# A change to a kernel

A Trainium2 kernel in Tile. Each change is traced through the code before it is run; then its result is given, and at the end why.

## The inputs

The reference program's inputs, by name, type and shape:

~~~text
x: float32 [4, 256, 64, 64]
L0_conv_smooth_w: float32 [256, 256, 3, 3]
L0_conv_smooth_b: float32 [256]
L0_conv_gn1_w: float32 [256]
L0_conv_gn1_b: float32 [256]
L0_conv_g_w: float32 [128, 256]
L0_conv_g_b: float32 [128]
L0_conv_theta_w: float32 [128, 256]
L0_conv_theta_b: float32 [128]
L0_conv_phi_w: float32 [128, 256]
L0_conv_phi_b: float32 [128]
L0_conv_w_w: float32 [256, 128]
L0_conv_w_b: float32 [256]
L0_conv_gn2_w: float32 [256]
L0_conv_gn2_b: float32 [256]
L1_conv_g_norm: float32 [1, 256, 1, 1]
L1_conv_w_qkv: float32 [384, 256]
L1_conv_w_out: float32 [256, 128]
L1_conv_b_out: float32 [256]
L1_conv_g_out: float32 [1, 256, 1, 1]
L2_conv_Wd1: float32 [8, 256]
L2_conv_bd1: float32 [8]
L2_conv_Wd2: float32 [2304, 8]
L2_conv_bd2: float32 [2304]
L2_conv_Wp1: float32 [8, 256]
L2_conv_bp1: float32 [8]
L2_conv_Wp2: float32 [65536, 8]
L2_conv_bp2: float32 [65536]
L2_conv_bias: float32 [256]
L3_conv_experts: float32 [4, 256, 256, 1, 1]
L3_conv_w1: float32 [64, 256]
L3_conv_w2: float32 [4, 64]
~~~

## The kernel

This version passes the check below. Parts that the changes do not touch are left out, as marked.

~~~python
from contextlib import ExitStack
import concourse.bass as bass
import concourse.tile as tile
from concourse import mybir
from concourse.masks import make_identity
from concourse._compat import with_exitstack
F32 = mybir.dt.float32
AF = mybir.ActivationFunctionType
ALU = mybir.AluOpType
AX = mybir.AxisListType
P = 128
NH = 2
HW = 64
N = HW * HW
# ... lines 15 to 18 left out
R = 8
# ... lines 20 to 25 left out
IY, IX = HW // MY, HW // MX
# ... lines 27 to 34 left out
class Chain:
# ... lines 36 to 47 left out
    def pending(self):
        while self.due:
# ... lines 50 to 56 left out
    def steps(self):
        credit = 0.0
        for part in (self.layers, self.pending()):
            for n in part:
# ... lines 61 to 68 left out
                while credit >= 1:
# ... lines 70 to 73 left out
def conv_preact_fast(ctx: ExitStack, tc: tile.TileContext, guard, x, wc, wtpg, ww, wqkv, wout, w1cat, wd2,
# ... lines 75 to 197 left out
    def filter_down(rows):
        for h in range(NH):
# ... lines 200 to 202 left out
            elif rows == (5,):
                nc.scalar.copy(u1[:, 5, h], w[2])
            elif rows == (1, 2):
                ends, mid = k4("ends")[:, 0:3 * NH * P], k4("mid")[:, 0:3 * NH * P]
                nc.scalar.mul(mid, w[1], 1 / 6)
                tt(ends, w[0], w[2], ALU.add)
                stt(u1[:, 1, h], ends, -1 / 6, mid, ALU.mult, ALU.subtract)
                stt(u1[:, 2, h], ends, -1 / 6, mid, ALU.mult, ALU.add)
            else:
                far, mid = k4("far")[:, 0:3 * NH * P], k4("mid2")[:, 0:3 * NH * P]
                nc.scalar.mul(far, w[2], 1 / 6)
                nc.scalar.mul(mid, w[1], 1 / 12)
                stt(far, w[0], 1 / 24, far, ALU.mult, ALU.add)
                tt(u1[:, 3, h], far, mid, ALU.add)
                tt(u1[:, 4, h], far, mid, ALU.subtract)
# ... lines 218 to 220 left out
    def filter_across(a):
        ends = u1[:, a].rearrange("p h (j o) -> p h j o", j=3)
        s, mid = (t.rearrange("p (h o) -> p h o", h=NH)
                  for t in (wk.tile([P, 512], F32, tag="inv", name="ends2"), k2("middle") if a == 4 else junk()))
# ... lines 225 to 229 left out
        nc.scalar.mul(mid, ends[:, :, 1], 0.5)
        tt(s, ends[:, :, 0], ends[:, :, 2], ALU.add)
        stt(both[0], s, 0.5, mid, ALU.mult, ALU.add)
        stt(both[1], s, 0.5, mid, ALU.mult, ALU.subtract)
# ... lines 234 to 236 left out
    def filters_across(w):
# ... lines 238 to 244 left out
        for a in range(TY):
            t = loaded[a]
            f = big[:, a % 2, n:n + (TX - 2) * NH * NH * P].rearrange("p (k h o) -> p k h o", k=TX - 2, h=NH)
            first, mid, last = (t[:, :, j, :] for j in range(3))
            for op, *args in ((tt, f[:, 0], first, last, ALU.add), (tt, f[:, 1], f[:, 0], mid, ALU.subtract),
                              (tt, f[:, 0], f[:, 0], mid, ALU.add), (stt, f[:, 2], last, 4.0, first, ALU.mult, ALU.add),
                              (stt, f[:, 3], mid, -2.0, f[:, 2], ALU.mult, ALU.add),
                              (stt, f[:, 2], mid, 2.0, f[:, 2], ALU.mult, ALU.add)):
# ... lines 253 to 364 left out
    def down(a, image, A, T, prior=None):
# ... lines 366 to 372 left out
        if a == 1:
            return [(stt, o[:, h], rows_of(k, h), -4.0, rows_of(k + 2, h), mul, add)
                    for h in range(NH) for o, k in ((A, 2), (T, 1))] + [(tt, A[:, h], A[:, h], T[:, h], add) for h in range(NH)]
        if a == 3:
            return [(tt, o[:, h], rows_of(k + 2, h), rows_of(k, h), sub) for h in range(NH) for o, k in ((A, 2), (T, 1))] + [
                (stt, A[:, h], T[:, h], 2.0, A[:, h], mul, add) for h in range(NH)]
        return [(stt, A[:, h], T[:, h], -2.0 if a == 2 else -4.0, prior[:, h], mul, add) for h in range(NH)]
    def down_plain(a, to, prior=None):
# ... lines 381 to 424 left out
    def joiner(st, factor=None):
# ... lines 426 to 433 left out
        def products(a, k, v, u):
# ... lines 435 to 446 left out
        def joined(a, k, ps):
            for oh in range(NH):
# ... lines 449 to 455 left out
                elif k == 2:
                    tt(even, one[oh], p, ALU.add)
                    tt(odd, one[oh], p, ALU.subtract)
                elif k == 0:
# ... lines 460 to 484 left out
        return products, joined, row_products, rows_joined, operations, stats
    def planar_joiner(st):
# ... lines 487 to 502 left out
        def products(a, pair, v, u):
# ... lines 504 to 515 left out
        def joined(a, pair, ps, end):
# ... lines 517 to 524 left out
            elif not end:
# ... lines 526 to 538 left out
        return products, joined, rows_joined, operations, stats, sums_of, lambda: joined_moments(st, sums, minus)
# ... lines 540 to 575 left out
    def normed_relu(b, st, hops=0):
# ... lines 577 to 583 left out
        def piece(c, h):
            cols = bass.ts(c, CH)
            if b > 0:
                tiles = bass.ts(c, IY // 4)
                for k in range(MY):
                    nc.scalar.activation(
                        image[:, h, tiles, k, :].rearrange("p i (t j) -> p i j t", j=MX),
                        outs[:, h, k].rearrange("p j (i t) -> p i j t", t=IX)[:, tiles], AF.Relu,
# ... lines 592 to 599 left out
    def convolve(w, b, pace):
# ... lines 601 to 607 left out
        products, joined, rows_joined, joining, stats, sums_of, moments = planar_joiner(st)
        rest, begun = [], []
# ... lines 610 to 613 left out
        def some(n):
            for _ in range(min(n, len(rest))):
                op, *args = rest.pop(0)
                op(*args)
                owe(1.22)
        def multiply(a, pair, v, u, after):
            ps = products(a, pair, v, u)
# ... lines 621 to 623 left out
        def join(a, pair, ps):
            dst = joined(a, pair, ps, False)
            owe(1.4)
            if pair == (3, 4):
                if a == 5:
                    some(len(rest))
                w.later(1, lambda: joined(a, pair, ps, True))
                owe(2.7)
            elif pair == (1, 2):
                pass
            elif a == 4:
                for oh in range(NH):
                    rest.extend(joining(a, oh, dst[oh]))
                for j in range(4):
                    w.later(1 + j, lambda: some(3))
# ... lines 639 to 643 left out
            elif a == 2:
                for oh in range(NH):
                    rest.extend(joining(a, oh, dst[oh]))
                for j in range(3):
                    w.later(1 + j, lambda: some(2))
            else:
                some(len(rest))
# ... lines 651 to 679 left out
    def convolve_first(w):
# ... lines 681 to 690 left out
        products, joined, row_products, rows_joined, _, stats = joiner(st)
# ... lines 692 to 707 left out
        last = [(a, k, products(a, k, v, f)) for a, k, v, f in across_all(2, ra)]
        for row, rows in ((3, rc), (4, rb)):
# ... lines 710 to 714 left out
            for i, (a, k, v, f) in enumerate(this):
                if i + 1 < TX1:
                    t = joined(*last[i + 1])
                this[i] = (a, k, products(a, k, v, f))
# ... lines 719 to 721 left out
            last = this
        y3 = row_products(5, ra)
        for i in range(1, TX1):
            t = joined(*last[i])
# ... lines 726 to 731 left out
        for oh in range(NH):
# ... lines 733 to 782 left out
    def attend(b):
# ... lines 784 to 894 left out
        for i in range(NQ * NM):
# ... lines 896 to 911 left out
            elif m == 1:
                tt(tot, probs[i - 1], probs[i], ALU.add)
            elif m > 1:
# ... lines 915 to 1019 left out
    def linear_attention(w, b, big, qT, k4, st, sh, sums):
# ... lines 1021 to 1101 left out
        last = None
        for c in range(NC):
# ... lines 1104 to 1107 left out
            elif b + 2 < B and c % 2 == 0:
# ... lines 1109 to 1115 left out
            if last is not None:
                context(c - 1, *last)
            if c + 1 < NC:
                xt = tokens(rinv, banks)
            last = this
        yield 1
        context(NC - 1, *last)
# ... lines 1123 to 1137 left out
        cmT = k2("cmT")[:, 0:P]
        tt(cmT, pe[:, 0:P], avg32, ALU.mult)
        yield None
        pw = bank("ps_w2")
        nc.tensor.matmul(pw[:, 0:NH * P], cmT, wout_s, start=True, stop=True)
        w2 = k2("w2")[:, 0:NH * P]
        stt(w2, pw[:, 0:NH * P], HD * float(HD) ** -0.5, bo_s, ALU.mult, ALU.add)
        w.settle()
        yield None
        st = stats_tile()
        def outputs(c):
            zr = sp.tile([P, 4], F32, name="zr", bufs=3)
            banks = []
            for s in range(2):
                ps = bank("ps_o").rearrange("p (j o) -> p j o", j=2)
                for j in range(2):
                    nc.tensor.matmul(ps[:, j, :], qT[:, bass.ts(4 * c + 2 * s + j, P)], w2, start=True, stop=True)
                for j in range(2):
                    nc.scalar.activation(junk()[:, 0:NH * P], ps[:, j, :], AF.Square, accum_out=zr[:, 2 * s + j:2 * s + j + 1])
                banks.append(ps)
            return zr, banks
        def root(zr):
            nc.vector.tensor_scalar(zr, zr, 1e-24, None, ALU.max)
            rsqrt(zr, zr)
        def scaled(zr, banks):
            z = k4("z").rearrange("p (j o) -> p j o", j=4)
            if alone:
                for j in range(4):
                    src = banks[j // 2][:, j % 2, :]
                    if j < 3:
                        nc.scalar.activation(z[:, j, :], src, AF.Copy, scale=zr[:, j:j + 1])
                    else:
                        nc.vector.tensor_scalar(z[:, j, :], src, zr[:, j:j + 1], None, ALU.mult)
                return z
            tt(z[:, 0:2, :], banks[0], zr[:, 0:2].unsqueeze(2).to_broadcast([P, 2, NH * P]), ALU.mult)
            for j in (2, 3):
                nc.scalar.activation(z[:, j, :], banks[1][:, j - 2, :], AF.Copy, scale=zr[:, j:j + 1])
            return z
        def added(c, z, halves=range(NH)):
            cols = bass.ts(c, 512)
            for h in halves:
                pt = bank("ps_zt")
                for j in range(4):
                    nc.tensor.transpose(pt[:, bass.ts(j, P)], z[:, j, bass.ts(h, P)], ident)
                stt(big[:, h, cols], pt, gains[:, 1, h:h + 1], big[:, h, cols], ALU.mult, ALU.add)
                nc.vector.bn_stats(st[:, h, c, :], big[:, h, cols])
        if alone:
            this, last = outputs(0), None
            root(this[0])
            for c in range(NC):
                after = outputs(c + 1) if c + 1 < NC else None
                if after is not None:
                    root(after[0])
                z = scaled(*this)
                if last is not None:
                    added(c - 1, last)
                this, last = after, z
                w.settle()
                if c in (2, 4):
                    w.fill(1)
                yield 1
            warm(2)
            added(NC - 1, last)
            w.fill(3)
            return st
        last = None
        for c in range(NC):
            zb = outputs(c)
            root(zb[0])
            yield 0.65
            if last is not None:
                added(c - 1, last)
            last = scaled(*zb)
            w.settle()
            if c in (2, 4):
                w.fill(1)
            yield 0.65
        yield 1
        added(NC - 1, last)
        return st
# ... lines 1218 to 1225 stand in the diff
        while left:
            best = None
            for engine in free:
                ready = []
                for j in left:
                    name, on, us, after, rank, emit, takes, frees = j
                    if on == engine and all(a in ends for a in after) and len(spare) >= takes:
                        at = [ends[a][1] + (0.2 if ends[a][0] != on else 0.0) for a in after]
                        ready.append((max([free[on]] + at + sorted(spare)[:takes]), rank, j))
                if ready:
                    first = min(r[0] for r in ready)
                    pick = min((r for r in ready if r[0] <= first + 0.05), key=lambda r: r[1])
                    if best is None or pick[0] < best[0]:
                        best = pick
            start, _, (name, on, us, after, rank, emit, takes, frees) = best
            left.remove(best[2])
            emit()
            free[on] = start + us
            ends[name] = on, free[on]
            spare = sorted(spare)[takes:] + [free[on] + 0.1] * len(frees)
    def generated(w, b, big, k4, st, sh, diag):
        if diag is not None:
            diag, diag_all = diag
        if diag is None:
            yield None
        mv, gm, rstd = yield from group_finish(st, avg8, 1e-5, sh, (), (0, 0) if diag is None else (0, 1))
        if diag is not None:
            w.fill(1)
        pivot = sp.tile([P, NH], F32, name="pivot", bufs=1)
        tt(pivot, sh, mv[:, :, 0], ALU.subtract)
        nb = norm_bias(gm, rstd, sh)
        off = sp.tile([P, NH], F32, name="off")
        tt(off, gm, sh, ALU.subtract)
        w1n = sp.tile([P, NH, HP], F32, name="w1n", bufs=1)
        tt(w1n, w1_s, rstd.unsqueeze(2).to_broadcast([P, NH, HP]), ALU.mult)
        hs = sp.tile([HT * HP, NC3], F32, name="hs", bufs=1)
        nc.gpsimd.memset(hs, 0.0)
        yield None
        pb1 = bank("ps_b1")
        for t in range(HT):
            for h in range(NH):
                nc.tensor.matmul(pb1[bass.ts(t, HP), 0:1], w1n[:, h, :], off[:, h:h + 1], start=(h == 0), stop=(h == NH - 1))
        b1n = sp.tile([HT * HP, 1], F32, name="b1n", bufs=1)
        tt(b1n, b1_s, pb1[0:HT * HP, 0:1], ALU.subtract)
        pk = k2("pk")
        nc.sync.dma_start(out=pk, in_=bp2)
        def load_wp2(j):
            t = pool4("wp2").rearrange("p (r o) -> p r o", r=2)
            nc.sync.dma_start(out=t, in_=wp2[:, bass.ts(j, 2), :])
            return t
        if diag is not None:
            slices = [load_wp2(j) for j in range(R // 2)]
        def hidden(g):
            blocks = list(range(g * HT, min((g + 1) * HT, N // 512)))
            ps = bank("ps_h")
            for h in range(NH):
                for t, c in enumerate(blocks):
                    nc.tensor.matmul(ps[bass.ts(t, HP), :], w1n[:, h, :], big[:, h, bass.ts(c, 512)],
                                     start=(h == 0), stop=(h == NH - 1))
            rows = slice(0, len(blocks) * HP)
            nc.scalar.activation(junk()[rows, :], ps[rows, :], AF.Relu, bias=b1n[rows, :], accum_out=hs[rows, g:g + 1])
        for c in range(N // 512):
            if c < NC3:
                hidden(c)
            h, q = c % 2, c // 2
            normed = xin[:, h, bass.ts(q, CH // HW), :], big[:, h, bass.ts(q, CH)].rearrange("p (y x) -> p y x", x=HW)
            if diag is not None and (h == 1 or q > 1):
                nc.vector.tensor_scalar(*normed, rstd[:, h:h + 1], nb[:, h:h + 1], ALU.mult, ALU.add)
            else:
                nc.scalar.activation(*normed, AF.Identity, bias=nb[:, h:h + 1], scale=rstd[:, h:h + 1])
            if c == NC3 and diag is None:
                w.settle()
                w.fill(1)
            yield 0.5
        pooled = sp.tile([HT * HP, 1], F32, name="pooled", bufs=1)
        nc.vector.tensor_reduce(pooled, hs, AX.X, ALU.add)
        pd = sp.tile([HT * HP, 2 * R], F32, name="pd", bufs=1)
        nc.vector.tensor_scalar(pd, same, pooled, 1.0 / N, ALU.mult, ALU.mult)
        yield 1
        ppl = bank("ps_pool")
        nc.tensor.matmul(ppl[:, 0:2 * R], ones[0:HT * HP, :], pd, start=True, stop=True)
        w.fill(3 if diag is None else 1)
# ... lines 1308 to 1318 left out
        if diag is not None:
# ... lines 1320 to 1339 left out
        def pointwise_added(c, res):
# ... lines 1341 to 1343 left out
                                               accum_out=sums[:, 0, oh, c:c + 1])
            def squares():
                for oh in range(NH):
                    nc.scalar.activation(junk(), big[:, oh, cols], AF.Square, bias=pivot[:, oh:oh + 1],
                                         accum_out=sums[:, 1, oh, c:c + 1])
            if diag is None:
                w.later(1, squares)
            else:
                squares()
        def taps(i, some=TAPS, over=slice(0, CH // HW)):
            c, h = PARTS[i]
            dst = dw[i].rearrange("p (y x) -> p y x", x=HW)[:, over, :]
            for ty, tx in some:
                dx = tx - 1
                x0, x1 = max(0, -dx), min(HW, HW - dx)
                k = h * 9 + 3 * ty + tx
                y = c * rows + ty
                stt(dst[:, :, x0:x1], xp[:, h, y + over.start:y + over.stop, x0 + dx:x1 + dx], dk[:, k:k + 1],
                    dst[:, :, x0:x1], ALU.mult, ALU.add)
                yield 0.66
        def mix_kernel(slices, js):
            for j in js:
                stt(pk, slices[j // 2][:, j % 2, :], pb[:, R + j:R + j + 1], pk, ALU.mult, ALU.add)
        dw = {}
        def in_order(mine):
            dw[mine[0]] = centre(mine[0])
            slices = [load_wp2(0), load_wp2(1)]
            for n, i in enumerate(mine):
                if n + 1 < len(mine):
                    dw[mine[n + 1]] = centre(mine[n + 1])
                for wait in taps(i):
                    yield wait * (EASED if n > 1 and b < B - 2 else 1)
                if n == 0:
                    for j in range(R):
                        mix_kernel(slices, [j])
                        if j % 2 == 1 and j // 2 + 2 < R // 2:
                            slices.append(load_wp2(j // 2 + 2))
                        yield 0.35
                c, h = PARTS[i]
                if h == NH - 1:
                    d = [dw[2 * c + h] for h in range(NH)]
                    for s in range(2):
                        w.later(1 + s, lambda c=c, s=s, d=d: pointwise(c, s, d))
            yield 2
            yield from w.pending()
        def halves_of_three():
            yield from w.pending()
            scaled_taps = [diag_rest[:, bass.ts(n, 512)] for n in range(TAP_TILES)]
            tiles, banks, wide = {}, {}, 63 / 64
            jobs, chain = [], []
            def job(name, engine, us, after, rank, emit, takes=0, frees=()):
                jobs.append((name, engine, us, after, rank, emit, takes, frees))
            def pixels(t):
                return t.rearrange("p (y x) -> p y x", x=HW)
            def half_tile(k, h):
                if (k // 2, h) not in tiles:
                    tiles[k // 2, h] = k4("dw")
                return tiles[k // 2, h][:, bass.ts(k % 2, 512)]
            def shifted(k, h, ty, dx):
                x0, x1 = max(0, -dx), min(HW, HW - dx)
                return x0, x1, xp[:, h, k * RB + ty:(k + 1) * RB + ty, x0 + dx:x1 + dx]
            def weight(h, t):
                return dk[:, h * 9 + 3 * t[0] + t[1]:h * 9 + 3 * t[0] + t[1] + 1]
            def middle(k, h, bank_of):
                if bank_of:
                    banks[k, h] = bank("ps_acc")
                nc.scalar.activation(pixels(banks[k, h] if bank_of else half_tile(k, h)), xin[:, h, bass.ts(k, RB), :],
                                     AF.Copy, scale=weight(h, (1, 1)))
            def on_vector(k, h, some):
                acc = banks[k, h]
                for t in some:
                    x0, x1, src = shifted(k, h, t[0], t[1] - 1)
                    to = half_tile(k, h) if t == ENDING[-1] else acc
                    stt(pixels(to)[:, :, x0:x1], src, weight(h, t), pixels(acc)[:, :, x0:x1], ALU.mult, ALU.add)
                if to is not acc:
                    del banks[k, h]
            def scaled_tap(k, h, t, n):
                x0, x1, src = shifted(k, h, t[0], t[1] - 1)
                nc.scalar.activation(pixels(scaled_taps[n])[:, :, x0:x1], src, AF.Copy, scale=weight(h, t))
            def on_pool(k, h, t, n):
# ... lines 1424 to 1436 stand in the diff
                for ty, tx in some:
                    nc.scalar.activation(diag[:, 3 * ty + tx, :], ident, AF.Copy, scale=weight(1, (ty, tx)))
            def mixing(j):
                first, last = j == 0, j == R - 1
                if first:
                    banks["pk"] = bank("ps_pk")
                acc = banks["pk"]
                stt(pk if last else acc, slices[j // 2][:, j % 2, :], pb[:, R + j:R + j + 1], pk if first else acc,
                    ALU.mult, ALU.add)
                if last:
                    del banks["pk"]
            def point(k, oh):
                ps = banks[k, "out", oh] = bank("ps_pw")
                for h in range(NH):
                    nc.tensor.matmul(ps, pk[:, h * NH * P + oh * P:h * NH * P + (oh + 1) * P],
                                     tiles[k // 2, h][:, bass.ts(k % 2, 512)], start=(h == 0), stop=(h == NH - 1))
                if k % 2 == 1 and oh == NH - 1:
                    for h in range(NH):
                        del tiles[k // 2, h]
            def added(k, oh):
                cols = bass.ts(k, 512)
                nc.vector.scalar_tensor_tensor(big[:, oh, cols], banks.pop((k, "out", oh)), 1.0, big[:, oh, cols], ALU.mult,
                                               ALU.add, accum_out=sums[:, 0, oh, k:k + 1])
            def square(k, oh):
                nc.scalar.activation(junk(), big[:, oh, bass.ts(k, 512)], AF.Square, bias=pivot[:, oh:oh + 1],
                                     accum_out=sums[:, 1, oh, k:k + 1])
            for j in range(R):
                job(("mix", j), E.DVE, 0.65, [("mix", j - 1)] if j else [], -5, lambda j=j: mixing(j),
                    j == 0, ["mix"] if j == R - 1 else [])
            for n in range(3):
                job(("diag", n), E.Activation, 0.97, [], -0.85 + 0.25 * n, lambda n=n: diagonals(ALL[3 * n:3 * n + 3]))
            late = len(w.unsettled)
            for n, f in enumerate(w.unsettled):
                job(("late", n), E.Activation, 0.66, [], 4 + 1.5 * n, f, 0, ["late"])
# ... lines 1471 to 1487 stand in the diff
                    job(("qm", x), E.Activation, 0.66, [], rank - 0.9, lambda x=x: middle(*x, False))
                    for i, t in enumerate(ENDING):
                        n = len(chain)
                        job(("qt", x, i), E.Activation, 0.64, [chain[n - TAP_TILES]] if n >= TAP_TILES else [], rank - 0.9 + 0.1 * i,
                            lambda x=x, t=t, n=n: scaled_tap(*x, t, n % TAP_TILES))
                        job(("q", x, i), E.Pool, 1.32, [("qt", x, i), ("qm", x)] + chain[-1:], rank,
                            lambda x=x, t=t, n=n: on_pool(*x, t, n % TAP_TILES))
                        chain.append(("q", x, i))
                    done[x] = ("q", x, 7)
            for k in range(N // 512):
                rank = max(HALVES.index((k, h)) for h in range(NH))
                for oh in range(NH):
                    job(("out", k, oh), E.PE, 1.72, [done[k, h] for h in range(NH)] + [("mix", R - 1)] + [("out", k, 0)] * oh, rank - 0.5,
                        lambda k=k, oh=oh: point(k, oh), 1)
                    job(("sum", k, oh), E.DVE, 0.65, [("out", k, oh)], rank - 1.2, lambda k=k, oh=oh: added(k, oh), 0, ["out"])
                    job(("sq", k, oh), E.Activation, 0.85, [("sum", k, oh)], rank + 1.5, lambda k=k, oh=oh: square(k, oh))
            emit_by_start(jobs, {E.PE: 0.5, E.Activation: 0.1, E.DVE: 0.0, E.Pool: 0.0}, 8 - late)
        if diag is None:
            yield from in_order(range(len(PARTS)))
        else:
            yield from halves_of_three()
        sh2 = sp.tile([P, NH], F32, name="sh2")
        tt(sh2, sh, vec_s[:, V_L2B, :], ALU.add)
        return st, sh2
    def mixed(w, b, big, k4, st, sh, held):
        ex = []
        for j in range(NE // 2):
            ex.append(pool4("ex").rearrange("p (k o) -> p k o", k=2))
            nc.sync.dma_start(out=ex[j], in_=experts[:, bass.ts(j, 2), :])
        alone = held is None and b == B - 1
        if alone:
            w.fill(1)
        mv, gm, rstd = yield from group_finish(st, avg8, 1e-5, sh, (), (0, 1) if alone else (0, 0))
        if alone:
            warm(2)
        off = sp.tile([P, NH], F32, name="off")
        tt(off, gm, sh, ALU.subtract)
        pool = sp.tile([P, NH], F32, name="rpool", bufs=1)
        tt(pool, mv[:, :, 0], gm, ALU.subtract)
        tt(pool, pool, rstd, ALU.mult)
        yield None
        ph = bank("ps_hid")
        for h in range(NH):
            nc.tensor.matmul(ph[0:EH, 0:1], rw1_s[:, h, :], pool[:, h:h + 1], start=(h == 0), stop=(h == NH - 1))
        hid = sp.tile([EH, 1], F32, name="hid", bufs=1)
        nc.vector.tensor_scalar(hid, ph[0:EH, 0:1], 0.0, None, ALU.max)
        hb = k2("hb")[0:EH, 0:P]
        nc.vector.tensor_scalar(hb, ones[0:EH, :], hid, None, ALU.mult)
        yield None
        if alone:
            warm(1)
        pl = bank("ps_log")
        nc.tensor.matmul(pl[:, 0:NE], hb, rw2_s, start=True, stop=True)
        nm = sp.tile([P, 1], F32, name="lnm", bufs=1)
        nc.vector.tensor_reduce(nm, pl[:, 0:NE], AX.X, ALU.max, negate=True)
        al = sp.tile([P, NE], F32, name="al", bufs=1)
        asum = sp.tile([P, 1], F32, name="asum", bufs=1)
        nc.scalar.activation(al, pl[:, 0:NE], AF.Exp, bias=nm, accum_out=asum)
        nc.vector.reciprocal(asum, asum)
        nc.vector.tensor_scalar(al, al, asum, None, ALU.mult)
        w.fill(3)
        scales = sp.tile([P, NH, NE], F32, name="scales", bufs=1)
        for h in range(NH):
            nc.vector.tensor_scalar(scales[:, h, :], al, rstd[:, h:h + 1], None, ALU.mult)
        mix = k2("wm").rearrange("p (h o) -> p h o", h=NH)
        wm = []
        for h in range(NH):
            wm.append(mix[:, h, :] if held is None else filter_tile("wmh")[:, 0, :])
            for j in range(NE):
                e = ex[j // 2].rearrange("p k (h o) -> p k h o", h=NH)[:, j % 2, h, :]
                if j == 0:
                    nc.vector.tensor_scalar(wm[h], e, scales[:, h, 0:1], None, ALU.mult)
                else:
                    stt(wm[h], e, scales[:, h, j:j + 1], wm[h], ALU.mult, ALU.add)
                if j % 2 == 1:
                    yield 0.6
            tt(wm[h][:, bass.ts(h, P)], wm[h][:, bass.ts(h, P)], ident, ALU.add)
        yield 0.5
        b3 = sp.tile([P, NH], F32, name="b3", bufs=1)
        def bias():
# ... lines 1568 to 1603 left out
        for i, (c, oh) in enumerate(pieces):
# ... lines 1605 to 1610 left out
    def tail(b, big, qT, k4=k4, diag=None, xs_in=None, held=None):
        def layers(w):
            st, sh, sums = yield from nonlocal_out(w, b, big, k4, xs_in)
            st = yield from linear_attention(w, b, big, qT, k4, st, sh, sums)
            st, sh = yield from generated(w, b, big, k4, st, sh if sums is None else sh[0], diag)
            if b + 2 < B:
                load_x(b + 2)
            elif b + 2 == B:
# ... lines 1619 to 1639 left out
    E = mybir.EngineType
    with tc.manual_schedule(engines={E.PE, E.Activation, E.DVE, E.Pool, E.SP}):
        run(Chain(convolve_first).steps())
        run(project(first=True))
        for b in range(B - 1):
# ... lines 1645 to 1650 left out
            while next(attention, False):
# ... lines 1652 to 1655 left out
        diag = tpg[:, NH, 0:9 * P].rearrange("p (k q) -> p k q", k=9), tpg[:, NH, :]
        attention = attend(B - 1)
        run(Chain(tail(B - 2, big, qT, held=held), 1.14).steps(), attention)
        end = Chain(tail(B - 1, tpg[:, 0:NH, :], tpg[:, NH, :], in_turns(spare, k4), diag, x_cols), held=held)
        last = end.steps()
        while next(attention, False):
            pass
        next(last)
# ... lines 1664 to 1666 left out
        run(last)
# ... lines 1668 to 1838 left out
        for oh in range(NH):
# ... lines 1840 to 1887 left out
        for oh in range(NH):
# ... lines 1889 to 2132 left out
def _laid_out(i):
    import numpy as np
    def halves(v):
        return v.reshape(NH, P).T
# ... lines 2137 to 2142 left out
    return {
# ... lines 2144 to 2146 left out
        "ww": i["L0_conv_w_w"].T,
        "wqkv": i["L1_conv_w_qkv"].reshape(3 * HID, NH, P).transpose(2, 1, 0),
        "wout": i["L1_conv_w_out"].T,
# ... lines 2150 to 2156 left out
        "rw2": i["L3_conv_w2"].T,
# ... lines 2158 to 2181 left out
~~~

## The check

Each version is built for the chip and then run in the instruction-level simulator with its race detector on. The run must end, and the outputs must be finite and agree with the reference within bounds. A version can fail by a data race, a semaphore race, a deadlock, NaN or inf, wrong values, a read of memory that it has not written, or a refusal by the build. The simulator fills memory that was never written with NaN and refuses most reads of bytes that still belong to an earlier tile. Tile gives a tile its slot at its first write; tiles of one tag take their slots in the order in which the code first writes them, while other ready work may be reordered; a deadlock over slots is found when the kernel is built. The race detector takes semaphore waits and drains, with what follows from them, as order. Queue order serves between TensorE's matmuls and transposes, except in the row-tile case below; on another engine it does not order a compute instruction's write after an earlier compute instruction's read, whatever the distance. It also counts as data races, when nothing orders them, two engines on one PSUM bank and 32-partition quadrant, reads included; two matmuls from different row tiles of one tiling mode into one bank and quadrant; and two Pool instructions in which different Q7 cores both read or both write the same 16 partitions, the cores being counted from each operand's start partition. A wait on an engine's compute instruction covers its earlier compute instructions. Most reads of SBUF or PSUM bytes last written under another tensor's name are refused, padding included.

## Change 1, to the kernel above

~~~diff
--- before.py
+++ after.py
@@ -1218,8 +1218,10 @@
     TAPS = [(i, j) for i in range(3) for j in range(3) if (i, j) != (1, 1)]
     ENDING = [t for t in TAPS if t[1] != 1] + [(0, 1), (2, 1)]
     ALL = [(1, 1)] + ENDING
-    SHARES = ("VQQVQVQQ", "TTVTVTVV")
-    HALVES = [(1, 0)] + [(k, h) for k in range(N // 512) for h in range(NH) if (k, h) != (1, 0)]
+    ON_POOL = ((0, 0), (1, 1), (2, 0), (4, 1), (6, 0))
+    ON_TENSOR = {(0, 1): 1, (3, 1): 7, (5, 1): 9, (6, 1): 9, (7, 1): 9}
+    HALVES = [(0, 0), (3, 0), (1, 0), (3, 1), (7, 0), (5, 0), (0, 1), (6, 0), (6, 1), (2, 1), (2, 0), (4, 0), (1, 1), (5, 1),
+              (7, 1), (4, 1)]
     TAP_TILES = 5
     def emit_by_start(jobs, free, banks):
         ends, spare, left = {}, [0.0] * banks, list(jobs)
@@ -1424,13 +1426,13 @@
                 x0, x1, _ = shifted(k, h, t[0], t[1] - 1)
                 acc = pixels(half_tile(k, h))[:, :, x0:x1]
                 nc.gpsimd.tensor_tensor(acc, acc, pixels(scaled_taps[n])[:, :, x0:x1], ALU.add)
-            def on_tensor(k, h, some):
+            def on_tensor(k, h, some, last):
                 if some[0] == ALL[0]:
                     banks[k, h] = bank("ps_dw")
                 for t in some:
                     x0, x1, src = shifted(k, h, t[0], t[1] - 1)
                     nc.tensor.matmul(pixels(banks[k, h])[:, :, x0:x1], diag[:, 3 * t[0] + t[1], :], src,
-                                     start=(t == ALL[0]), stop=(t == ALL[-1]))
+                                     start=(t == ALL[0]), stop=(t == last))
             def taken(k, h):
                 nc.scalar.copy(half_tile(k, h), banks.pop((k, h)))
             def diagonals(some):
@@ -1471,17 +1473,27 @@
             w.unsettled = []
             done = {}
             for rank, (k, h) in enumerate(HALVES):
-                x, whose = (k, h), SHARES[h][k]
-                if whose == "V":
-                    job(("mid", x), E.Activation, 0.66, [], rank - 1.5, lambda x=x: middle(*x, True), 1)
-                    for i in range(4):
-                        job(("v", x, i), E.DVE, 1.4, [("v", x, i - 1) if i else ("mid", x)], rank,
-                            lambda x=x, i=i: on_vector(*x, ENDING[2 * i:2 * i + 2]), 0, ["v"] if i == 3 else [])
-                    done[x] = ("v", x, 3)
-                elif whose == "T":
+                x = (k, h)
+                products = ON_TENSOR.get(x, 0)
+                if x not in ON_POOL and products < 9:
+                    if products:
+                        last = ("t", x, 0)
+                        job(last, E.PE, 0.857 * products, [("diag", i) for i in range(-(-products // 3))], rank - 2,
+                            lambda x=x, n=products: on_tensor(*x, ALL[:n], ALL[n - 1]), 1)
+                    else:
+                        last = ("mid", x)
+                        job(last, E.Activation, 0.66, [], rank - 1.5, lambda x=x: middle(*x, True), 1)
+                    rest = ALL[max(1, products):]
+                    while rest:
+                        name, some, rest = ("v", x, len(rest)), rest[:2], rest[2:]
+                        job(name, E.DVE, 0.74 * len(some), [last], rank, lambda x=x, some=some: on_vector(*x, some), 0,
+                            [] if rest else ["v"])
+                        last = name
+                    done[x] = last
+                elif x not in ON_POOL:
                     for i in range(3):
                         job(("t", x, i), E.PE, 2.57, [("diag", i)] + [("t", x, i - 1)] * (i > 0), rank,
-                            lambda x=x, i=i: on_tensor(*x, ALL[3 * i:3 * i + 3]), i == 0)
+                            lambda x=x, i=i: on_tensor(*x, ALL[3 * i:3 * i + 3], ALL[-1]), i == 0)
                     job(("taken", x), E.Activation, 0.6, [("t", x, 2)], rank - 1.5, lambda x=x: taken(*x), 0, ["t"])
                     done[x] = ("taken", x)
                 else:
~~~

### Trace

1. Hunks in order.
 - Hunk 1 removes `SHARES`, adds `ON_POOL` and `ON_TENSOR`, and replaces the almost ascending `HALVES` by a hand-made order. It touches every rank and the order in which "dw" tiles are first written.
 - Hunk 2 gives `on_tensor` a parameter `last` that decides `stop`. It touches PSUM banks `banks[k, h]`.
 - Hunk 3 rebuilds the jobs: a half may begin in PSUM by 1 or 7 matmuls and be finished by VectorE; full TensorE halves keep `taken`. It touches the bank count in `emit_by_start`, `done`, and the tiles made by `half_tile`.

2. Is every half covered once? The h=0 entries of `HALVES` are k = 0,3,1,7,5,6,2,4 and the h=1 entries are 3,0,6,2,1,5,7,4, so all 16 appear once. Pool takes (0,0),(6,0),(2,0),(1,1),(4,1) in that order. TensorE takes (6,1),(5,1),(7,1) wholly. VectorE finishes (3,0),(1,0),(3,1),(7,0),(5,0),(0,1),(2,1),(4,0). Closed.

3. Are the diagonals right for the shared halves? `diagonals` uses `weight(1, (ty, tx))`, which is h=1 only. Every `ON_TENSOR` key has h=1. For 7 products, `range(-(-7 // 3))` gives diag 0, 1 and 2; for 1 product it gives diag 0, which holds `ALL[0:3]`. The weights exist before they are read.

4. Are all taps added once? `ALL` is (1,1) and then the eight of `ENDING`, ending in (0,1),(2,1). With 7 products, `rest = ALL[7:]` is (0,1),(2,1): one job ("v",x,2) that frees "v". With 1 product, `rest` has eight entries, named 8,6,4,2, and only the last frees. The tuple assignment evaluates its right side with the old `rest`, so names and slices agree. With 0 products, `middle(*x, True)` writes the (1,1) tap and the same eight follow.

5. Is the PSUM accumulation legal? The first matmul is (1,1) at full width with `start=True`; `stop` falls on `ALL[n - 1]`. The Trainium skill (PSUM page) states that `last_mm` has no observable effect and that VectorE may write 4-byte PSUM elements, which F32 is. VectorE's read follows the matmul job through the bank. No later matmul adds onto the VectorE result, so the written bits do not matter. The final tap (2,1) has dx = 0 and writes the entire half into SBUF, then `del banks[k, h]`. Closed.

6. Can the bank account starve? Every holder ("t", "mid", "out", "mix", "late") is freed by jobs that take no bank themselves, so the greedy loop always has a ready job. Lambdas bind `x`, `some` and `n` by default arguments. Closed.

7. Does the tile dictionary survive the new order? `half_tile` keeps one tile per pair: `if (k // 2, h) not in tiles: tiles[k // 2, h] = k4("dw")`. `point` drops it: `if k % 2 == 1 and oh == NH - 1: ... del tiles[k // 2, h]`. That assumes the odd k of a pair is the last to be multiplied. The "out" dependencies name `done[k, h]` for its own k only and do not order k=2 before k=3.

8. The ranks of the pairs. k=0 has maximum 6 and k=1 has 12: even first. k=6 has 8 and k=7 has 14: even first. k=3 has indices 1 and 3, maximum 3; k=2 has 9 and 10, maximum 10: odd first. k=5 has 5 and 13; k=4 has 11 and 15: odd first. The old order ran upwards in k apart from (1,0), so the odd half was normally last.

9. Middle trip, pair (2,3), in the emitter's times. VectorE: mixing 8 × 0.65 = 5.2, (3,0) 5.92, (1,0) 5.92, (3,1) 1.48, about 18.5. `point(3, 0)` starts near 18.7 and `point(3, 1)` near 20.4, which deletes `tiles[1, 0]` and `tiles[1, 1]`. Pool runs (0,0) to about 12.2, (6,0) to 22.7, then (2,0) to about 33.

10. What had (2,0) written by then? Its job ("qm", (2,0)) has `after` `[]`, so ScalarE may emit it in any gap; it calls `half_tile(2, 0)`, which returns the tile already holding (3,0) or makes it. ScalarE work of lower rank by 20.4 sums to about 19 to 21 with four late jobs, less with fewer; the count `late` comes from left-out lines. So the middle may fall before or shortly after the deletion.

11. If it falls before, `on_pool` of (2,0) runs after the deletion. `acc = pixels(half_tile(k, h))` then calls `k4("dw")` for a fresh tile, and `tensor_tensor(acc, acc, ...)` reads it as its first access. The middle tap sits in the abandoned tile. That is a read of bytes never written under that name. If it falls after, a new tile serves k=2 alone and that pair is harmless.

12. Pair (4,5). (5,0) ends on VectorE near 31 and (5,1) is a full TensorE half, so `point(5, 1)` comes around 35 to 45, depending on banks. (4,1) is the last Pool half, from about 44 to 54, and its "qm" at rank 14.1 also has no dependency, so it may be emitted earlier. A middle before the deletion repeats the fault of step 11. (4,0) ends near 50; were it before the deletion, `tiles[k // 2, h]` in `point(4, ...)` would raise a missing key instead. Nothing in the code forces the safe order for either pair.

13. Are there enough "dw" slots? T(0,*) now lives until (1,1), the fourth Pool half, and all eight pair tiles can be live together, with recreated ones added. The slots of `in_turns(spare, k4)` are in left-out lines, so a slot deadlock can neither be shown nor excluded.

14. Weighing. The arithmetic, weights and bank account hold. The deletion in `point` contradicts the new order for two pairs. Its likeliest result is a Pool read-modify-write on a fresh, unwritten tile; a missing key while building and a slot deadlock rank below it. A pass needs both middles to be emitted after their deletions, and enough slots. The forecast is a read of memory that was never written.

Verdict before the run: it reads memory that it has not written, or goes out of bounds (chance of passing: 27 in 100).

### Result

The version read memory that it had not written, or went out of bounds.

~~~text
RuntimeError: Attempt to read data for sbuf tensor dw_15527 (id: 2025) accessed memory that's potentially conflicting with
  - z_15099 (line 83, id: 1975)
~~~

## Trying a fix

Step 11 found this: dw_15527 (id 2025) is the recreated "dw" tile, and z_15099 (id 1975, line 83) is the earlier tile whose bytes its unwritten half still holds. Keying tiles by k, with h choosing the columns, lets `point(k, 1)` delete safely in any order, for pairs (2,3) and (4,5).

~~~diff
--- before.py
+++ after.py
@@ -1399,7 +1399,7 @@
                 return t.rearrange("p (y x) -> p y x", x=HW)
             def half_tile(k, h):
-                if (k // 2, h) not in tiles:
-                    tiles[k // 2, h] = k4("dw")
-                return tiles[k // 2, h][:, bass.ts(k % 2, 512)]
+                if k not in tiles:
+                    tiles[k] = k4("dw")
+                return tiles[k][:, bass.ts(h, 512)]
             def shifted(k, h, ty, dx):
                 x0, x1 = max(0, -dx), min(HW, HW - dx)
@@ -1452,8 +1452,7 @@
                 for h in range(NH):
                     nc.tensor.matmul(ps, pk[:, h * NH * P + oh * P:h * NH * P + (oh + 1) * P],
-                                     tiles[k // 2, h][:, bass.ts(k % 2, 512)], start=(h == 0), stop=(h == NH - 1))
-                if k % 2 == 1 and oh == NH - 1:
-                    for h in range(NH):
-                        del tiles[k // 2, h]
+                                     tiles[k][:, bass.ts(h, 512)], start=(h == 0), stop=(h == NH - 1))
+                if oh == NH - 1:
+                    del tiles[k]
             def added(k, oh):
                 cols = bass.ts(k, 512)
~~~

Both "out" jobs of k wait for both of its halves, and the second follows the first, so nothing touches a tile after its deletion. Eight tiles of unchanged size are made. By the emitter's times about six are live together, fewer than with delayed deletion by pairs. A slot deadlock remains the main risk, because the slot count and `in_turns` are in left-out lines; a pass is likelier. Chance of passing: 77 in 100.

The patched version passed the check.

The pass confirms that `tiles[k]`, dropped only after `point(k, 1)`, removes the stale read; the patched version was not run on a chip. It cures the fault, adds no dependency between jobs and gives up only the tile shared by two k. The count of about six live tiles was an estimate over left-out lines, which the pass does not measure. Another place is the deletion in `point`, delayed until both k of a pair are multiplied.

## Why change 1 failed

The rule comes from the check: most reads of bytes that still belong to an earlier tile are refused. So a lazily made tile may be dropped only when no later job needs bytes already written in it; a job that starts afresh in a new tile, as in the harmless case of step 11, breaks nothing. In the passing kernel the near-ascending `HALVES` ranks put the even k of each pair first; no dependency did. By the code, a chip would add taps onto stale values and lose the middle tap (not run).

The trace in hindsight. The forecast was right. Steps 7, 8 and 11 decided it. Recounted, the ranks (3 against 10, 13 against 15), the 18.52 on VectorE and the 1.32 for each Pool tap hold.

Steps 9, 10 and 12 rest on the cost figures and on `late`, whose value comes from left-out lines, so which pair fails first stays open. Step 13 rests on left-out slots: the patched version shows that they suffice for eight tiles freed one k at a time, not for eight pair tiles live together. The missing key of step 12 cannot arise in the patched version, since only `point(k, 1)`, which follows `point(k, 0)`, deletes `tiles[k]`.

To carry over. When a change reorders jobs that share a lazily created tile, check that whatever drops the tile waits for every job that still needs its contents, not only for those that the old order put last.
